# A change to a kernel

A Trainium2 kernel in raw Bass. Each change is traced through the code before it is run; then its result is given, and at the end why.

## The inputs

From the reference program:

~~~python
kernel_name = 'mk_adaln_d4_jaxref_r8_23a7aa'
~~~

The reference program's inputs, by name, type and shape:

~~~text
L0_attn_x: float32 [16, 256, 128]
L0_attn_wqkv: float32 [3072, 128]
L0_attn_wo: float32 [128, 1024]
L0_attn_q_norm_w: float32 [64]
L0_attn_k_norm_w: float32 [64]
L0_ffn_Wg: float32 [8, 128]
L0_ffn_W1: float32 [8, 256, 128]
L0_ffn_b1: float32 [8, 256]
L0_ffn_W2: float32 [8, 256, 128]
L0_ffn_b2: float32 [8, 256]
L0_ffn_W3: float32 [8, 128, 256]
L0_ffn_b3: float32 [8, 128]
L0_c: float32 [16, 128]
L0_wmod: float32 [128, 768]
L1_attn_emb_weight: float32 [32, 16]
L1_attn_qkv_w: float32 [3072, 128]
L1_attn_o_w: float32 [128, 1024]
L1_ffn_Wq: float32 [128, 128]
L1_ffn_bq: float32 [128]
L1_ffn_Wk: float32 [128, 128]
L1_ffn_bk: float32 [128]
L1_ffn_Wv: float32 [128, 128]
L1_ffn_bv: float32 [128]
L1_ffn_Wo: float32 [128, 128]
L1_ffn_bo: float32 [128]
L1_ffn_gW: float32 [128, 8]
L1_ffn_gb: float32 [8]
L1_ffn_W1: float32 [8, 128, 256]
L1_ffn_b1: float32 [8, 256]
L1_ffn_W2: float32 [8, 256, 128]
L1_ffn_b2: float32 [8, 128]
L1_ffn_ln1_g: float32 [128]
L1_ffn_ln1_b: float32 [128]
L1_ffn_ln2_g: float32 [128]
L1_ffn_ln2_b: float32 [128]
L1_c: float32 [16, 128]
L1_wmod: float32 [128, 768]
L2_attn_qw: float16 [128, 128]
L2_attn_kw: float16 [128, 128]
L2_attn_vw: float16 [128, 128]
L2_attn_ow: float16 [128, 128]
L2_ffn_gate_w: float32 [16, 128]
L2_ffn_gate_b: float32 [16]
L2_ffn_We1: float32 [16, 128, 64]
L2_ffn_be1: float32 [16, 64]
L2_ffn_We2: float32 [16, 64, 128]
L2_ffn_be2: float32 [16, 128]
L2_ffn_We3: float32 [16, 128, 64]
L2_ffn_be3: float32 [16, 64]
L2_ffn_ws1: float32 [128, 128]
L2_ffn_bs1: float32 [128]
L2_ffn_ws2: float32 [128, 128]
L2_ffn_bs2: float32 [128]
L2_ffn_ws3: float32 [128, 128]
L2_ffn_bs3: float32 [128]
L2_c: float32 [16, 128]
L2_wmod: float32 [128, 768]
L3_attn_W_qkv: float32 [128, 384]
L3_attn_b_qkv: float32 [384]
L3_attn_W_out: float32 [128, 128]
L3_attn_b_out: float32 [128]
L3_ffn_W_r: float32 [128, 128]
L3_ffn_W_k: float32 [128, 128]
L3_ffn_W_v: float32 [128, 128]
L3_ffn_mu_r: float32 [128]
L3_ffn_mu_k: float32 [128]
L3_c: float32 [16, 128]
L3_wmod: float32 [128, 768]
~~~

## The kernel

This version passes the check below. Parts that the changes do not touch are left out, as marked.

~~~python
import numpy as np
# ... lines 2 to 7 stand in the diff
F16 = mybir.dt.float16
BF16 = mybir.dt.bfloat16
ALU = mybir.AluOpType
ACT = mybir.ActivationFunctionType
AXX = mybir.AxisListType.X
# ... lines 13 to 15 left out
        self.sem, self.n = sem, 0
    def up(self):
        self.n += 1
        return 1
class Bank:
    def __init__(self, t, full, free):
        self.t, self.full, self.free, self.n = t, full, free, 0
    def use(self):
        self.n += 1
        return Use(self.t, self.full, self.free, self.n)
class Use:
    def __init__(self, t, full, free, n):
        self.t, self.full, self.free, self.n, self.before = t, full, free, n, n - 1
@dataclass
class Stage:
    tensor: Callable
    vector: Callable
    scalar: Callable
    gpsimd: Callable
    sync: Callable
@dataclass
class Guest:
    steps: int
    take: Callable
    tensor: Callable
    vector: Callable
    scalar: Callable
    gpsimd: Callable
# ... lines 44 to 49 stand in the diff
    ctx = ExitStack()
    with ctx:
        sem = lambda n: ctx.enter_context(nc.semaphore(n))
        NB = 48960
# ... lines 54 to 56 left out
        BK = [Bank(banks[i], sem(f"full{i}"), sem(f"free{i}")) for i in range(8)]
        top = [0]
        def place(n):
            top[0] = base + n
        def alloc(n):
            o = top[0]
            top[0] += n
            assert top[0] <= NB, top[0]
            return big[:, o:o + n]
        X = alloc(32 * 128).rearrange("p (t c) -> p t c", c=128)
# ... lines 67 to 73 left out
        WA = alloc(4096)
        WF = alloc(6400)
        WM = alloc(768)
        CT = alloc(16)
        MODS = [alloc(4 * 16).rearrange("p (k b) -> p k b", k=4) for _ in range(2)]
        GA = alloc(16 * 256).rearrange("p (b k) -> p b k", b=16)
# ... lines 80 to 101 left out
        ld_wa, ld_wf, ld_wm, ld_wi, ld_tri = (sem(f"ld_{n}") for n in ("wa", "wf", "wm", "wi", "tri"))
        ld_bias, ld_wg = sem("ld_bias"), sem("ld_wg")
        st_table = sem("st_table")
        st_gates, ld_ga, ld_gf = sem("st_gates"), sem("ld_ga"), sem("ld_gf")
        st_out = sem("st_out")
# ... lines 107 to 112 left out
        gated = sem("gated")
# ... lines 114 to 116 left out
        def fence():
# ... lines 118 to 126 left out
            def sync(e):
                for other in "pvag":
                    e.wait_ge(done[other], n)
            return Stage(meet("p"), meet("v"), meet("a"), meet("g"), sync)
        def act(e, o, i, f, bias=0.0, scale=1.0):
            return e.activation(o, i, f, bias=bias, scale=scale)
        def mm(e, o, l, r_, start, stop):
            return e.matmul(o, l, r_, start=start, stop=stop, skip_group_check=True)
        residuals = [0]
        def residual_vector(e, n, tile, y, gcol):
            if n >= 2:
                e.wait_ge(added, n - 1)
            return e.tensor_tensor(TMP[n % 2], y, GA[:, tile // 2, gcol:gcol + 128], ALU.mult)
        def residual_gpsimd(e, n, tile):
            e.tensor_tensor(X[:, tile, :], X[:, tile, :], TMP[n % 2], ALU.add).then_inc(added, 1)
# ... lines 142 to 149 left out
        def rstd_gpsimd(e, own, n, k0, signal):
            e.tensor_scalar(rs[:, k0:k0 + n], mv[:, k0:k0 + n, 1], 1e-5, None, ALU.add).then_inc(own.sem, own.up())
            e.wait_ge(own.sem, own.n)
            e.tensor_tensor(rs[:, k0:k0 + n], rs[:, k0:k0 + n], EPS[:, 0:n], ALU.pow).then_inc(signal, 1)
        def by_places(c):
# ... lines 155 to 157 left out
        class Norm:
# ... lines 159 to 169 left out
            def stats(self, e, c, i0=0, i1=4):
                if self.c0 == 0:
                    e.wait_ge(ld_x[c], 16)
                elif i0 == 0:
                    e.wait_ge(added, self.r0 - 32 + self.ready(c))
                stats_vector(e, self.ov, [X[:, self.tiles(c)[i], :] for i in range(i0, i1)], self.slot(c) + i0, mean_made if i1 == 4 else None)
            def rstd(self, e, c):
                e.wait_ge(mean_made, self.c0 + c + 1)
                rstd_gpsimd(e, self.og, 4, self.slot(c), rstd_made)
            def normed(self, e, c, i0=0, i1=4):
# ... lines 180 to 190 left out
            def turn(self, e, c):
# ... lines 192 to 198 left out
            def modulated(self, e, c, dst):
# ... lines 200 to 209 left out
            def modulated_tiles(self, e, c, dst):
# ... lines 211 to 219 left out
            def wait_made(self, e, c):
                s = self.slots["ln", c]
                e.wait_ge(s.free, s.n)
        def start_up():
            def sync(e):
# ... lines 225 to 231 left out
                for k in range(8):
                    e.dma_start(X[:, 4 * k:4 * k + 4, :], dr["x"][:, 4 * k:4 * k + 4, :]).then_inc(ld_x[k], 16)
# ... lines 234 to 236 left out
                e.dma_start(WF[:, 6144:6312], dr["wf0"][:, 6144:6312]).then_inc(ld_wg, 16)
                e.dma_start(TRI, dr["tri"]).then_inc(ld_tri, 16)
            def vector(e):
                e.wait_ge(ld_small, 16)
                e.tensor_copy(IDB, IDF)
                e.tensor_copy(IDX[:, 0:64], IDF[:, 64:128])
                e.tensor_copy(IDX[:, 64:128], IDF[:, 0:64])
                e.memset(EPS[:, 0:16], -0.5).then_inc(constants_made, 1)
            def tensor(e):
                e.wait_ge(constants_made, 1)
            return Stage(tensor, vector, nothing, tensor, sync)
        class Modulation:
# ... lines 249 to 264 left out
            def scalar(self, e):
                e.wait_ge(ld_wm, 32 * (self.k + 1))
                act(e, self.sc, CT, ACT.Silu).then_inc(silu_made, 1)
            def gate(self, e, dst, tmp, src, u):
                own = self.own
                e.tensor_scalar(tmp, src, 0.0, 2.0, ALU.is_ge, ALU.mult)
                e.tensor_scalar(dst, src, -1.0, 0.25, ALU.mult, ALU.max).then_inc(own.sem, own.up())
# ... lines 272 to 275 left out
            def vector(self, e, ug, uc):
# ... lines 277 to 285 left out
                self.gate(e, self.gr[0:16, :], self.tmp[0:16, :], ug.t[0:16, 0:256], ug).then_inc(gates_made, 1)
            def sync(self, e):
                e.wait_ge(gates_made, self.k + 1)
                e.dma_start(dr["gates"], self.gr[0:16, :]).then_inc(st_gates, 16)
                e.wait_ge(st_gates, 16 * (self.k + 1))
                e.dma_start(GA[:, :, 0:128], dr["gates"][:, 0:128].partition_broadcast(128)).then_inc(ld_ga, 16)
        def second_gates(e, k):
            e.dma_start(GA[:, :, 128:256], dr["gates"][:, 128:256].partition_broadcast(128)).then_inc(ld_gf, 16)
# ... lines 294 to 297 left out
            def tensor(e):
                m.tensor(e, ug, uc)
                e.wait_ge(ld_emb, 32)
                mm(e, ut.t[0:16, :], emb[0:32, :], oh[0:32, :], True, True).then_inc(ut.full, 1)
            def vector(e):
                m.vector(e, ug, uc)
                e.wait_ge(ut.full, ut.n)
                e.tensor_copy(gsb[0:16, :], ut.t[0:16, :]).then_inc(ut.free, 1)
            def sync(e):
                e.wait_ge(ut.free, ut.n)
                e.dma_start(dr["scratch"], gsb[0:16, :]).then_inc(st_table, 16)
                m.sync(e)
                second_gates(e, 0)
# ... lines 311 to 318 left out
        def wide_attention(layer):
            causal = layer == 0
            top[0] = base
            own_v, own_g = Own(sem(f"wide_v{layer}")), Own(sem(f"wide_g{layer}"))
# ... lines 323 to 348 left out
            p0, r0, b0, c0 = 128 * wides[0], residuals[0], 16 * wides[0], 64 * wides[0]
            wides[0] += 1
            residuals[0] += 32
            ring = BK[5:8]
            taken = [0]
            slots = {}
            hosted = not causal
            last = 128 + 2
            guests_at = 120 if causal else 112
            ahead = 2 if causal else 1
            v_at = (2, 3, 4, 7)
            def take(*key, ring=ring):
                slots[key] = ring[taken[0] % len(ring)].use()
                taken[0] += 1
# ... lines 363 to 386 left out
            norm = Norm(own_v, own_g, MODS[layer % 2], 0, slots, r0)
            def hosted_step(i, step):
                first = {1: (0, 2), 2: (2, 5), 3: (5, 8)}.get(i, (0, 0))
                for u in range(*first):
                    step(-1, -1, -1, u)
                if i >= 4:
                    for u in (2 * i - 8, 2 * i - 7):
                        step(-1, 0, 0, u)
            def fill(e, s):
                if s.before:
                    e.wait_ge(s.free, s.before)
                return s.t
            def empty(e, s):
                e.wait_ge(s.full, s.n)
                return s.t
# ... lines 402 to 465 left out
            def scores(e, p):
# ... lines 467 to 474 left out
                bank = [banks[2 * (p % 2) + i] for i in range(2)]
# ... lines 476 to 482 left out
                for qt in range(2):
                    w = 128 if causal and qt == 0 else 256
                    at = 0 if qt == 0 else width - 256
# ... lines 486 to 490 left out
            def turn(e, p):
                e.wait_ge(pair_exped, p0 + p + 1)
                for i in range(2):
                    for blk in range(width // 128):
                        at = width // 128 * i + (blk if causal else 2 * (blk % 2) + blk // 2)
# ... lines 496 to 521 left out
            def tensor_hosted(e, i):
                if i == 0:
                    e.wait_ge(ld_wa, 16 * (layer + 1))
                hosted_step(i, lambda *at: tensor_prepare(e, *at))
# ... lines 526 to 731 left out
            def exps(e, p):
# ... lines 733 to 738 left out
                for qt in range(2):
                    at = 0 if qt == 0 else width - 256
# ... lines 741 to 822 left out
            def gpsimd(e):
                if causal:
                    begun(lambda *at: gpsimd_tick(e, *at))
                for t in range(last):
                    gpsimd_tick(e, t, t // 8 + ahead, t // 8 + 1, t % 8)
                    if 0 <= t - guests_at < guest.steps:
                        guest.gpsimd(e, t - guests_at)
# ... lines 830 to 862 left out
            tail = Guest(4, lambda i: take_tick(128 + left[i], 16, 17, left[i], ring=BK[6:8]),
# ... lines 864 to 867 left out
            _, guest = yield start, tail
# ... lines 869 to 889 left out
        gated_n = [0]
        def keep_top2(e, own, src, n, E, tri, dst, w1, w2):
# ... lines 892 to 898 left out
            at = own.n
# ... lines 900 to 909 left out
        def moe(k, E, X1=None):
            pairs = k == 2
            own, own_g = Own(sem(f"moe_v{k}")), Own(sem(f"moe_g{k}"))
# ... lines 913 to 970 left out
            def take(ring, *key):
                r = rings[ring]
                slots[key] = r[taken[ring] % len(r)].use()
                taken[ring] += 1
# ... lines 975 to 992 left out
            def steps(t):
                c, u = t // nunit, t % nunit
                found = [(c + ahead, p) for p in pieces if at[p] == u and c + ahead < 8]
                if pairs and t >= 9 and u == 2 and c + ahead - 1 < 8:
                    found = [(c + ahead - 1, "spread")] + found
                return found
# ... lines 999 to 1007 left out
            def fill(e, s):
                if s.before:
                    e.wait_ge(s.free, s.before)
                return s.t
            def empty(e, s):
                e.wait_ge(s.full, s.n)
                return s.t
# ... lines 1015 to 1096 left out
            def tensor_hosted(e, i):
                if i == 0:
                    weights_in(e)
                for c, p in hosted_step(i):
                    tensor_piece(e, c, p)
# ... lines 1102 to 1290 left out
            def vector_hosted(e, i):
# ... lines 1292 to 1355 left out
            def scalar_hosted(e, i):
                for c, p in hosted_step(i):
                    scalar_piece(e, c, p)
# ... lines 1359 to 1393 left out
            def gpsimd_hosted(e, i):
                for c, p in hosted_step(i):
                    if p == "stats":
                        norm.rstd(e, c)
# ... lines 1398 to 1437 left out
            def sync_hosted(e):
                if pairs:
                    start.mem_free(e)
                    for c in range(2):
                        sync_spread(e, c)
# ... lines 1443 to 1447 left out
            own_end = Guest(3, nothing, lambda e, i: None, lambda e, i: vector_finish(e, 7, i + 1), lambda e, i: None,
                            lambda e, i: gpsimd_finish(e, 7, i + 1), own_sync) if k == 1 else None
            tail, guest = yield start, own_end
# ... lines 1451 to 1470 left out
            if guest:
# ... lines 1472 to 1475 left out
                def mem_free(e):
                    if pairs:
                        s = slots["v", 6 * nunit + 7, 0]
                        e.wait_ge(s.free, s.n)
                guest.mem_free = mem_free
            yield Stage(tensor, vector, scalar, gpsimd, sync)
        def fill(e, s):
            if s.before:
                e.wait_ge(s.free, s.before)
            return s.t
        def empty(e, s):
            e.wait_ge(s.full, s.n)
            return s.t
# ... lines 1489 to 1522 left out
        scored, maxed, negated = sem("scored"), sem("maxed"), sem("negated")
        scored_t, exped, valued, o_out = sem("scored_t"), sem("exped"), sem("valued"), sem("o_out")
# ... lines 1525 to 1598 left out
        def narrow_attention(k):
            place(stack_top)
            own, own_g = Own(sem(f"narrow_v{k}")), Own(sem(f"narrow_g{k}"))
# ... lines 1602 to 1612 left out
            else:
                w16 = WA[:, 0:384].bitcast(F16)
                W = WA[:, 384:1152]
# ... lines 1616 to 1620 left out
            lag = 8
            p0, h0, v0, o0 = pairs_n[0], negs_n[0], valued_n[0], outs_n[0]
# ... lines 1623 to 1633 left out
            r0 = residuals[0]
            residuals[0] += 32 if causal else 0
            ring = BK[5:8]
            taken = [0]
            slots = {}
            norm = Norm(own, own_g, MODS[k % 2], 2 if k == 1 else 0, slots, r0)
            last = 128 + 9
            guests_at = 126 if k == 1 else 98
            def steps(t):
# ... lines 1643 to 1652 left out
            def hosted_step(i):
# ... lines 1654 to 1666 left out
            def take(*key, ring=ring):
                slots[key] = ring[taken[0] % len(ring)].use()
                taken[0] += 1
# ... lines 1670 to 1676 left out
            def tensor_piece(e, b, p):
                if p == "turn":
                    norm.turn(e, b)
                elif p in ("qk0", "qk1"):
# ... lines 1681 to 1684 left out
                    one, two = ((Wq, Wk) if k == 1 else (Wq, Wqs) if p == "qk0" else (Wk, Wks))
# ... lines 1686 to 1756 left out
            def tensor_hosted(e, i):
                if k == 1 and i == 0:
                    e.wait_ge(ld_wi, 16)
                if k == 2 and i == 3:
                    e.wait_ge(widened, 1)
                for b, piece in hosted_step(i):
                    tensor_piece(e, b, piece)
# ... lines 1764 to 1832 left out
            def vector_piece(e, b, p):
# ... lines 1834 to 1843 left out
                elif p in ("qk0", "qk1"):
# ... lines 1845 to 1851 left out
                    e.tensor_tensor(RT, bk, tab[:, 512 * qk:512 * qk + 512], ALU.mult).then_inc(s.free, 1)
# ... lines 1853 to 1872 left out
            def vector_post(e, step, b):
# ... lines 1874 to 1899 left out
                elif step == "d" and not causal:
                    for qt in range(2):
# ... lines 1902 to 1904 left out
                        e.tensor_scalar(Z[qt], Z[qt], mv[:, i, 0:1], rs[:, i:i + 1], ALU.subtract, ALU.mult).then_inc(z_normed, 1)
            def vector_hosted(e, i):
                if i == 0:
                    if k == 1:
                        e.wait_ge(ld_wi, 16)
                        e.tensor_scalar(bqs, bq, 8.0 ** -0.5, None, ALU.mult).then_inc(bias_scaled, 1)
                    else:
                        e.wait_ge(ld_wa, 64)
                        e.tensor_copy(W, w16).then_inc(widened, 1)
# ... lines 1914 to 1947 left out
            def scalar_hosted(e, i):
                for b, piece in hosted_step(i):
                    if b == 0 and piece == "qk0" and k == 1:
                        start.mem_free(e)
                        e.wait_ge(bias_scaled, 1)
                    scalar_piece(e, b, piece)
            def scalar_post(e, step, b):
                if step == "a":
# ... lines 1956 to 1960 left out
                    act(e, OTB[b % 2], bk[:, 0:256], ACT.Copy).then_inc(s.free, 1)
            def scalar(e):
                for t in range(last):
                    p = t - lag
                    if 0 <= p < 128:
# ... lines 1966 to 1969 left out
                        act(e, PT[p % 4][:, :, 0:width], two[:, :, 0:width], ACT.Exp).then_inc(exped, 1)
                    for g in value_at(t):
                        if g % 2 == 1:
# ... lines 1973 to 1977 left out
                            act(e, OV[b % 2][:, (g // 2) % 2, :], banks[4], ACT.Copy).then_inc(o_out, 1)
                    for h in neg(t):
# ... lines 1980 to 1983 left out
                        act(e, NT[h % 2], bk, ACT.Copy).then_inc(s.free, 1)
# ... lines 1985 to 1992 left out
            def negated_maxima(e, h):
                if causal:
                    e.wait_ge(both_maxed, h + 1)
                else:
                    e.wait_ge(maxed, p0 + 4 * h + 4)
# ... lines 1998 to 2003 left out
            def gpsimd_piece(e, b, p):
                if p == "stats1":
                    norm.rstd(e, b)
                elif p == "split":
                    parts.gpsimd(e, b)
            def gpsimd_hosted(e, i):
                for b, piece in hosted_step(i):
                    gpsimd_piece(e, b, piece)
            def gpsimd_post(e, step, b):
                for qt in range(2):
# ... lines 2014 to 2021 left out
                    elif step == "d" and not causal:
                        zb = Z[qt]
                        e.wait_ge(z_normed, n + 1)
                        e.tensor_tensor(zb, zb, LNW[:, 0:128], ALU.mult).then_inc(own_g.sem, own_g.up())
                        e.wait_ge(own_g.sem, own_g.n)
                        e.tensor_tensor(X1a[:, n, :], zb, LNW[:, 128:256], ALU.add).then_inc(x1_made, 1)
# ... lines 2028 to 2040 left out
            def sync_hosted(e):
                for b in range(2):
                    parts.out(e, b)
                    parts.back(e, b)
            def sync(e):
# ... lines 2046 to 2051 left out
                e.dma_start(WF[:, 0:dr[f"wf{k}"].shape[1]], dr[f"wf{k}"]).then_inc(ld_wf, 16)
                for b in range(2, 16):
# ... lines 2054 to 2059 left out
                    if k == 2 and b == 5:
                        e.wait_ge(gated, 32 * k)
# ... lines 2062 to 2072 left out
            own_end = Guest(4, lambda i: [take(step, b, ring=BK[6:8]) for step, b in own_tail(i) if step != "d"],
                            tail_do(tensor_post), tail_do(vector_post), tail_do(scalar_post), tail_do(gpsimd_post), nothing)
            tail, guest = yield start, own_end
# ... lines 2076 to 2079 left out
            guest.mem_free = lambda e: e.wait_ge(scored_t, p0 + 112)
            settled = [(b, b.n) for b in BK[0:5]] if k == 2 else []
            for t in range(last):
                for h in neg(t):
                    take("neg", h)
                for step, b in posts(t):
                    if step != "d":
                        take(step, b)
                for b, piece in steps(t):
                    take_piece(b, piece)
                if tail_at(t) >= 0:
                    tail.take(tail_at(t))
                if 0 <= t - guests_at < guest.steps:
                    guest.take(t - guests_at)
            yield Stage(tensor, vector, scalar, gpsimd, sync)
        def layer3_attention():
            place(20480)
            own, own_g = Own(sem("layer3_v")), Own(sem("layer3_g"))
            bi = WI[:, 512:643]
            HTF = WA.rearrange("p (i b t) -> p i b t", i=32, b=16)
            YT = X1A.rearrange("p (b t) -> p b t", b=16)
            OV = [alloc(512) for _ in range(2)]
            bqs = bqs1
# ... lines 2103 to 2109 stand in the diff
            parts = Parts(own_g, p0, 4, wait_qk)
            ring = [BK[6], BK[7], BK[5]]
            taken = [0]
            slots = {}
            norm = Norm(own, own_g, MODS[1], 0, slots, residuals[0], two_slots=True, tiles=by_places, same_order=True)
            def steps(t):
                found = [(t // 4 + ahead, p) for at, p, ahead in ((0, "qk", 3), (1, "split", 3), (2, "v", 2))
                         if at == t % 4 and t // 4 + ahead < 16]
                found += [(4 + (t - first) // 4, p) for first, p in ((2, "stats"), (3, "normed"), (5, "ln"))
                          if t >= first and (t - first) % 4 == 0 and (t - first) // 4 < 4]
                return found
            def hosted_step(i):
                found = [(c, p) for c in range(4) for p, at in (("stats", 0), ("normed", 1), ("ln", 3)) if 2 * c + at == i]
                return found + {10: [(0, "qk"), (0, "split")], 11: [(0, "v")], 12: [(1, "qk"), (1, "split")], 13: [(1, "v")],
                                14: [(2, "qk"), (2, "split")]}.get(i, [])
            def posts(t):
                return [(step, (t - late) // 2) for step, late in (("back", 7), ("a", 10), ("c", 11))
                        if t >= late and (t - late) % 2 == 0 and (t - late) // 2 < 32]
            def neg(t):
                return [(t - 3) // 2] if t >= 3 and t % 2 == 1 and (t - 3) // 2 < 32 else []
            def take(*key, ring=ring):
# ... lines 2131 to 2137 stand in the diff
                if p not in ("qk", "v"):
                    return
                if p == "qk" and g in (0, 8):
                    norm.wait_made(e, 3 if g == 0 else 7)
                s = slots[p, g]
                bk = fill(e, s)
# ... lines 2144 to 2154 left out
            def scores(e, u):
# ... lines 2156 to 2158 left out
                if u >= 1:
                    e.wait_ge(maxed, p0 + u)
# ... lines 2161 to 2169 left out
            def scores_t(e, u):
# ... lines 2171 to 2175 left out
                if u >= 1:
                    e.wait_ge(exped, p0 + u)
# ... lines 2178 to 2186 left out
            def value(e, u):
# ... lines 2188 to 2191 left out
                if half == 0 and it >= 1:
                    e.wait_ge(o_out, o0 + it)
                e.wait_ge(exped, p0 + u + 1)
# ... lines 2195 to 2205 left out
            def tensor_hosted(e, i):
                if i == 0:
                    e.wait_ge(ld_wi, 48)
                for g, p in hosted_step(i):
                    tensor_piece(e, g, p)
# ... lines 2211 to 2217 left out
            def tensor(e):
                for bank, n in settled:
                    e.wait_ge(bank.free, n)
                for t in range(last):
                    if t == 3:
                        e.wait_ge(gated, 96)
# ... lines 2224 to 2229 left out
                    for it in neg(t):
                        s = slots["neg", it]
                        e.wait_ge(negated, h0 + it + 1)
                        bk = fill(e, s)[:, 0:64].bitcast(BF16)
                        e.transpose(bk, MP[it % 2][:, 0:128], IDB).then_inc(s.full, 1)
                    for step, it in posts(t):
                        s = slots[step, it]
                        if step == "back":
                            e.wait_ge(o_out, o0 + it + 1)
                            bk = fill(e, s)
# ... lines 2240 to 2242 left out
                        elif step == "a":
                            v = slots["back", it]
                            e.wait_ge(v.free, v.n)
                            e.transpose(fill(e, s)[:, 0:128], OSN[it % 2], IDF).then_inc(s.full, 1)
                        else:
                            a = slots["a", it]
                            e.wait_ge(a.free, a.n)
                            mm(e, fill(e, s)[:, 0:128], Wo, OTB[it % 2][:, 0:128], True, True).then_inc(s.full, 1)
                    for g, p in steps(t):
# ... lines 2252 to 2259 stand in the diff
                if half == 0 and it >= 2:
                    e.wait_ge(negated, h0 + it - 1)
                m = MX[it % 2][:, 0:16].rearrange("p (e h j) -> p e h j", e=2, h=2)[:, :, half, :]
                e.tensor_reduce(m, PALL[:, 0:1024].rearrange("p (e j k) -> p e j k", e=2, j=4), AXX, ALU.max,
                                negate=True).then_inc(maxed, 1)
            def vector_piece(e, g, p):
                if p == "stats":
                    norm.stats(e, g)
                elif p == "normed":
                    norm.normed(e, g)
# ... lines 2270 to 2272 left out
                bk = empty(e, s)
                if p == "qk":
                    e.wait_ge(q_out, g + 1)
                    e.tensor_scalar(QKB[g % 2][:, 256:512], bk[:, 256:512], bi[:, 1:2], None, ALU.add).then_inc(s.free, 1)
# ... lines 2277 to 2283 left out
            def vector_post(e, step, it):
# ... lines 2285 to 2290 left out
                elif step == "c":
                    s = slots[step, it]
                    bk = empty(e, s)
                    e.scalar_tensor_tensor(out=YT[:, :, 8 * it:8 * it + 8],
                                           in0=bk[:, 0:128].rearrange("p (b t) -> p b t", b=16), scalar=bi[:, 2:3],
                                           in1=GT.unsqueeze(2).to_broadcast([128, 16, 8]),
                                           op0=ALU.add, op1=ALU.mult).then_inc(s.free, 1)
            def vector_hosted(e, i):
                if i == 0:
                    e.wait_ge(ld_wi, 48)
                    e.tensor_scalar(bqs, bi[:, 0:1], 8.0 ** -0.5, None, ALU.mult).then_inc(bias_scaled, 1)
                    ones_vector(e)
                for g, p in hosted_step(i):
                    vector_piece(e, g, p)
            def vector_y(e, c):
                s = slots["y", c]
                bk = empty(e, s)
                xs = X[:, 8 * (c % 4):8 * (c % 4) + 8, :].rearrange("p (i h) c -> p i h c", h=2)[:, :, c // 4, :]
                e.tensor_tensor(xs, xs, bk[:, :].rearrange("p (i c) -> p i c", i=4), ALU.add).then_inc(s.free, 1)
            def vector(e):
                pads_vector(e, True)
                for t in range(last):
                    if t < 64:
                        rowmax(e, t)
                    if t:
                        for step, it in posts(t - 1):
                            vector_post(e, step, it)
                        for g, p in steps(t - 1):
# ... lines 2319 to 2326 stand in the diff
                if p == "ln":
                    turned_back(e, g)
                if p != "qk":
                    return
                s = slots[p, g]
                bk = empty(e, s)
# ... lines 2333 to 2335 left out
            def scalar_hosted(e, i):
                for g, p in hosted_step(i):
                    if g == 0 and p == "qk":
                        start.mem_free(e)
                        e.wait_ge(bias_scaled, 1)
                    scalar_piece(e, g, p)
            def scalar(e):
                for t in range(last):
                    u = t - lag
                    if 0 <= u < 64:
# ... lines 2346 to 2348 left out
                        act(e, PT[u % 4], PALL[:, 1024:2048].rearrange("p (e x) -> p e x", e=2), ACT.Exp).then_inc(exped, 1)
                    for it in neg(t):
                        s = slots["neg", it]
                        bk = empty(e, s)[:, 0:64].bitcast(BF16)
                        if it >= 2:
                            e.wait_ge(scored_t, p0 + 2 * (it - 1))
                        act(e, NT[it % 2][:, 0:128], bk, ACT.Copy).then_inc(s.free, 1)
                    for u in values_at(t)[1:]:
# ... lines 2357 to 2361 left out
                        act(e, OV[it % 2], banks[4], ACT.Copy).then_inc(o_out, 1)
                    for step, it in posts(t):
                        if step == "a":
                            s = slots["a", it]
                            bk = empty(e, s)
                            if it >= 2:
                                v = slots["c", it - 2]
                                e.wait_ge(v.full, v.n)
# ... lines 2370 to 2375 stand in the diff
                elif p == "stats":
                    norm.rstd(e, g)
            def gpsimd_hosted(e, i):
                for g, p in hosted_step(i):
                    gpsimd_piece(e, g, p)
            def gpsimd(e):
                e.wait_ge(pads_made, 3)
                for t in range(last):
                    if t >= 2 and t % 2 == 0 and t // 2 - 1 < 32:
                        it = t // 2 - 1
                        e.wait_ge(maxed, p0 + 2 * it + 2)
                        if it >= 2:
                            s = slots["neg", it - 2]
                            e.wait_ge(s.full, s.n)
                        n = MP[it % 2][:, 0:128].rearrange("p (e x) -> p e x", e=2)[:, :, 0:16]
# ... lines 2391 to 2396 stand in the diff
                parts.out(e, 1)
                e.wait_ge(summed, 64)
                parts.back(e, 1)
                parts.out(e, 2)
            def sync(e):
                for g in range(3, 16):
                    parts.out(e, g)
                    parts.back(e, g - 1)
                    if g == 6:
                        e.wait_ge(gated, 96)
# ... lines 2407 to 2415 stand in the diff
                for it in neg(t):
                    take("neg", it)
                for step, it in posts(t):
                    take(step, it)
                for g, p in steps(t):
                    if p in ("qk", "v", "ln"):
# ... lines 2422 to 2550 stand in the diff
            e.dma_start(WI, dr["wi"]).then_inc(ld_wi, 16)
            e.dma_start(CT, dr["c1"]).then_inc(ld_wm, 16)
            e.dma_start(WM, dr["wmod1"]).then_inc(ld_wm, 16)
# ... lines 2554 to 2564 stand in the diff
        ends = [next(part) for part in parts]
# ... lines 2566 to 2573 stand in the diff
            for part in plan:
                part.sync(e)
        @block.tensor
        def _(e):
            for part in plan:
                part.tensor(e)
        @block.vector
        def _(e):
            for part in plan:
                part.vector(e)
        @block.scalar
        def _(e):
            for part in plan:
                part.scalar(e)
        @block.gpsimd
        def _(e):
            for part in plan:
# ... lines 2591 to 2658 left out
    up = lambda w: w.transpose(2, 0, 1).reshape(128, -1)
# ... lines 2660 to 2703 left out
~~~

## The check

Each version is built for the chip and then run in the instruction-level simulator with its race detector on. The run must end, and the outputs must be finite and agree with the reference within bounds. A version can fail by a data race, a semaphore race, a deadlock, NaN or inf, wrong values, a read of memory that it has not written, or a refusal by the build. The simulator fills memory that was never written with NaN and refuses most reads of bytes that still belong to an earlier tile. The race detector takes semaphore waits and drains, with what follows from them, as order. Queue order serves between TensorE's matmuls and transposes, except in the row-tile case below; on another engine it does not order a compute instruction's write after an earlier compute instruction's read, whatever the distance. It also counts as data races, when nothing orders them, two engines on one PSUM bank and 32-partition quadrant, reads included; two matmuls from different row tiles of one tiling mode into one bank and quadrant; and two Pool instructions in which different Q7 cores both read or both write the same 16 partitions, the cores being counted from each operand's start partition. A wait on an engine's compute instruction covers its earlier compute instructions. Most reads of SBUF or PSUM bytes last written under another tensor's name are refused, padding included.

## Change 1, to the kernel above

~~~diff
--- before.py
+++ after.py
@@ -2,6 +2,7 @@
 import concourse.bass as bass
 from concourse import mybir
 from contextlib import ExitStack
+from itertools import cycle
 from dataclasses import dataclass
 from typing import Callable
 F32 = mybir.dt.float32
@@ -44,6 +45,8 @@
     sync: Callable
     ht_free: Callable = None
     mem_free: Callable = None
+    x_ready: Callable = None
+    bank: Callable = None
 def nothing(e):
     return None
 def program(nc, dr, out, stages=STAGES):
@@ -2103,7 +2106,7 @@
             bias_scaled, q_out = sem("bias_scaled3"), sem("q_out3")
             Wq, Wk, Wv, Wo = (WI[:, 128 * i:128 * i + 128] for i in range(4))
             p0, h0, v0, o0 = pairs_n[0], negs_n[0], valued_n[0], outs_n[0]
-            lag, last = 4, 64 + 13
+            lag, last, guests_at = 4, 64 + 13, 44
             def wait_qk(e, g):
                 s = slots["qk", g]
                 e.wait_ge(s.free, s.n)
@@ -2131,7 +2134,7 @@
                 slots[key] = ring[taken[0] % len(ring)].use()
                 taken[0] += 1
             def y_at(t):
-                return [(t - 46) // 3] if t >= 46 and (t - 46) % 3 == 0 and (t - 46) // 3 < 4 else []
+                return [(t - 44) // 6] if t >= 44 and (t - 44) % 6 == 0 and (t - 44) // 6 < 4 else []
             def tensor_piece(e, g, p):
                 if p == "ln":
                     norm.turn(e, g)
@@ -2252,8 +2255,8 @@
                         tensor_piece(e, g, p)
                     for c in y_at(t):
                         tensor_y(e, c)
-                for c in range(4, 8):
-                    tensor_y(e, c)
+                    if 0 <= t - guests_at < guest.steps:
+                        guest.tensor(e, t - guests_at)
             def rowmax(e, u):
                 it, half = u // 2, u % 2
                 e.wait_ge(scored, p0 + u + 1)
@@ -2319,8 +2322,8 @@
                             vector_piece(e, g, p)
                         for c in y_at(t - 1):
                             vector_y(e, c)
-                for c in range(4, 8):
-                    vector_y(e, c)
+                        if 0 <= t - 1 - guests_at < guest.steps:
+                            guest.vector(e, t - 1 - guests_at)
             def turned_back(e, c):
                 norm.modulated_tiles(e, c, lambda i: HTF[:, 16 * (c // 4):16 * (c // 4) + 16, by_places(c)[i] // 2, :])
             def scalar_piece(e, g, p):
@@ -2370,6 +2373,8 @@
                             act(e, OTB[it % 2][:, 0:128], bk[:, 0:128], ACT.Copy).then_inc(s.free, 1)
                     for g, p in steps(t):
                         scalar_piece(e, g, p)
+                    if 0 <= t - guests_at < guest.steps:
+                        guest.scalar(e, t - guests_at)
             def gpsimd_piece(e, g, p):
                 if p == "split":
                     parts.gpsimd(e, g)
@@ -2391,6 +2396,8 @@
                         negate(e, own_g, MX[it % 2][:, 0:16].rearrange("p (e j) -> p e j", e=2), n.rearrange("p e (j a) -> p e j a", a=2))
                     for g, p in steps(t):
                         gpsimd_piece(e, g, p)
+                    if 0 <= t - guests_at < guest.steps:
+                        guest.gpsimd(e, t - guests_at)
             def sync_hosted(e):
                 parts.out(e, 0)
                 parts.back(e, 0)
@@ -2407,9 +2414,23 @@
                         second_gates(e, 3)
                         e.dma_start(WF[:, 0:dr["wf3"].shape[1]], dr["wf3"]).then_inc(ld_wf, 16)
                 parts.back(e, 15)
+                guest.sync(e)
             start = Guest(15, lambda i: [take(p, g, ring=BK[6:8]) for g, p in hosted_step(i) if p in ("qk", "v", "ln")],
                           tensor_hosted, vector_hosted, scalar_hosted, gpsimd_hosted, sync_hosted)
-            yield start, None
+            own_end = Guest(4, lambda i: take("y", 4 + i, ring=BK[5:8]), lambda e, i: tensor_y(e, 4 + i), lambda e, i: vector_y(e, 4 + i),
+                            lambda e, i: None, lambda e, i: None, nothing)
+            _, guest = yield start, own_end
+            def x_ready(e, c):
+                s = slots["y", c]
+                e.wait_ge(s.free, s.n)
+            def mem_free(e):
+                e.wait_ge(maxed, p0 + 64)
+                e.wait_ge(exped, p0 + 64)
+                e.wait_ge(o_out, o0 + 32)
+            def bank():
+                taken[0] += 1
+                return ring[(taken[0] - 1) % 3].use()
+            guest.x_ready, guest.mem_free, guest.bank = x_ready, mem_free, bank
             settled = [(b, b.n) for b in BK[0:4]]
             taken[0] = 0
             for t in range(last):
@@ -2422,129 +2443,170 @@
                         take(p, g)
                 for c in y_at(t):
                     take("y", c)
-            for c in range(4, 8):
-                take("y", c)
+                if 0 <= t - guests_at < guest.steps:
+                    guest.take(t - guests_at)
             yield Stage(tensor, vector, scalar, gpsimd, sync)
         def layer3_mix():
-            place(0)
             own, own_g = Own(sem("mix_v")), Own(sem("mix_g"))
             WR, WK, WV = (WF[:, 128 * i:128 * i + 128] for i in range(3))
-            mu = WF[:, 384:386]
-            om = alloc(2)
-            HP = [alloc(514).rearrange("p (b t) -> p b t", b=2) for _ in range(2)]
-            XR, XK, KA, RR = ([alloc(512) for _ in range(2)] for _ in range(4))
-            mix_made, squared, padded = sem("mix_made"), sem("squared"), sem("padded")
-            r0, d0 = residuals[0], gated_n[0]
-            residuals[0] += 32
-            gated_n[0] += 32
+            mu, om = WF[:, 384:386], WF[:, 386:388]
+            WR1, WR0, WK1, WK0 = (WF[:, 512 + 128 * i:640 + 128 * i] for i in range(4))
+            HP = [WF[:, 1024 + 516 * i:1540 + 516 * i].rearrange("p (i t) -> p i t", i=4) for i in range(4)]
+            KA = [WF[:, 3088 + 512 * i:3600 + 512 * i] for i in range(2)]
+            RR = [WF[:, 4112 + 512 * i:4624 + 512 * i] for i in range(2)]
+            squared, opened, padded, shares_made, folded = (sem(n) for n in ("squared", "opened", "padded", "shares_made", "folded"))
+            weighted, mixed = sem("weighted"), sem("mixed")
+            r0 = residuals[0]
             slots = {}
-            m_n, b_n = [0], [0]
-            norm = Norm(own, own_g, MODS[1], 2, slots, r0, two_slots=True)
-            v2 = lambda a: a.rearrange("p (b t) -> p b t", b=2)
-            def take_b(*key):
-                slots[key] = BK[b_n[0] % 6].use()
-                b_n[0] += 1
+            norm = Norm(own, own_g, MODS[1], 2, slots, r0, two_slots=True, tiles=by_places, same_order=True)
+            v4 = lambda a: a.rearrange("p (i c) -> p i c", i=4)
+            def places_of(a, c):
+                return a[:, 8 * (c % 4):8 * (c % 4) + 8, :].rearrange("p (i h) c -> p i h c", h=2)[:, :, c // 4, :]
+            def hosted_step(i):
+                pieces = (("stats", 0), ("rstd", 1), ("normed", 2), ("ln", 4), ("key", 6), ("gate", 8), ("val", 10), ("add", 11))
+                return [(c, p) for c in range(4) for p, at in pieces if 6 * c + at == i]
+            def steps(t):
+                return [(c, p) for late, p in ((0, "stats"), (0, "rstd"), (1, "ln"), (2, "val"), (2, "add"), (0, "normed"), (1, "key"), (1, "gate"))
+                        for c in (4 + t - late,) if 4 <= c < 8]
+            def take(c, p, bank):
+                if p in ("ln", "key", "gate", "val"):
+                    slots[p, c] = bank()
+            def tensor_piece(e, c, p):
+                if p == "ln":
+                    norm.turn(e, c)
+                if p not in ("key", "gate", "val"):
+                    return
+                s = slots[p, c]
+                if p == "val":
+                    e.wait_ge(squared, c + 1)
+                    bk = fill(e, s)
+                    for i in range(4):
+                        x = mm(e, bk[:, 128 * i:128 * i + 128], KA[c % 2][:, 128 * i:128 * i + 128], WV, True, True)
+                    x.then_inc(s.full, 1)
+                    return
+                if c == 0 and p == "key":
+                    e.wait_ge(folded, 4)
+                norm.wait_made(e, c)
+                bk, h = fill(e, s), HP[c % 4]
+                if p == "key":
+                    if c < 4:
+                        e.wait_ge(padded, 1)
+                    else:
+                        e.wait_ge(opened, c - 3)
+                    mm(e, v4(bk), WK1, h[:, :, 1:129], True, False)
+                    mm(e, v4(bk), WK0, h[:, :, 0:128], False, True).then_inc(s.full, 1)
+                else:
+                    for i in range(4):
+                        mm(e, bk[:, 128 * i:128 * i + 128], h[:, i, 1:129], WR1, True, False)
+                        x = mm(e, bk[:, 128 * i:128 * i + 128], h[:, i, 0:128], WR0, False, True)
+                    x.then_inc(s.full, 1)
+            def vector_piece(e, c, p, ready):
+                if p == "stats":
+                    ready(e, c)
+                    norm.stats(e, c)
+                elif p == "normed":
+                    norm.normed(e, c)
+                elif p == "val":
+                    s, g = slots["val", c], slots["gate", c]
+                    e.wait_ge(g.free, g.n)
+                    bk = empty(e, s)
+                    e.tensor_tensor(RR[c % 2], RR[c % 2], bk[:, :], ALU.mult).then_inc(s.free, 1)
+            def scalar_piece(e, c, p):
+                if p == "ln":
+                    norm.modulated_tiles(e, c, lambda i: HP[c % 4][:, i, 1:129])
+                elif p == "key":
+                    s = slots["key", c]
+                    bk = empty(e, s)
+                    if c >= 2:
+                        v = slots["val", c - 2]
+                        e.wait_ge(v.full, v.n)
+                    act(e, KA[c % 2], bk[:, :], ACT.Relu).then_inc(s.free, 1)
+                    e.wait_ge(s.free, s.n)
+                    act(e, KA[c % 2], KA[c % 2], ACT.Square).then_inc(squared, 1)
+                elif p == "gate":
+                    s = slots["gate", c]
+                    bk = empty(e, s)
+                    if c >= 2:
+                        e.wait_ge(mixed, c - 1)
+                    act(e, RR[c % 2], bk[:, :], ACT.Sigmoid).then_inc(s.free, 1)
+                    if c < 4:
+                        act(e, HP[c][:, :, 0:1], HP[c][:, :, 128:129], ACT.Copy).then_inc(opened, 1)
+            def gpsimd_piece(e, c, p):
+                if p == "rstd":
+                    norm.rstd(e, c)
+                elif p == "add":
+                    s, r, xs = slots["val", c], v4(RR[c % 2]), places_of(X, c)
+                    if c == 0:
+                        e.wait_ge(ld_gf, 64)
+                    e.wait_ge(s.free, s.n)
+                    e.tensor_tensor(r, r, GA[:, 4 * (c % 4):4 * (c % 4) + 4, 128:256], ALU.mult).then_inc(weighted, 1)
+                    e.wait_ge(weighted, c + 1)
+                    e.tensor_tensor(xs, xs, r, ALU.add).then_inc(mixed, 1)
+            def store(e, c):
+                e.wait_ge(mixed, c + 1)
+                e.dma_start(places_of(out, c), places_of(X, c)).then_inc(st_out, 16)
+            def tensor_hosted(e, i):
+                for c, p in hosted_step(i):
+                    tensor_piece(e, c, p)
+            def vector_hosted(e, i):
+                if i == 0:
+                    e.wait_ge(ld_wf, 64)
+                    e.tensor_scalar(om, mu, -1.0, 1.0, ALU.mult, ALU.add).then_inc(shares_made, 1)
+                    for h in HP:
+                        x = e.memset(h[:, :, 0:1], 0.0)
+                    x.then_inc(padded, 1)
+                for c, p in hosted_step(i):
+                    vector_piece(e, c, p, start.x_ready)
+            def scalar_hosted(e, i):
+                for c, p in hosted_step(i):
+                    scalar_piece(e, c, p)
+            def gpsimd_hosted(e, i):
+                for c, p in hosted_step(i):
+                    gpsimd_piece(e, c, p)
+                if i == 1:
+                    e.wait_ge(shares_made, 1)
+                    for j, W, one, rest in ((0, WR, WR1, WR0), (1, WK, WK1, WK0)):
+                        e.tensor_scalar(one, W, mu[:, j:j + 1], None, ALU.mult).then_inc(folded, 1)
+                        e.tensor_scalar(rest, W, om[:, j:j + 1], None, ALU.mult).then_inc(folded, 1)
+            def sync_hosted(e):
+                for c in range(4):
+                    store(e, c)
             def tensor(e):
-                e.wait_ge(ld_wf, 64)
-                for t in range(12):
-                    c = t - 4
-                    if 0 <= c < 8:
-                        s = slots["val", c]
-                        e.wait_ge(squared, c + 1)
-                        bk = fill(e, s)
-                        for i in range(4):
-                            x = mm(e, bk[:, 128 * i:128 * i + 128], KA[c % 2][:, 128 * i:128 * i + 128], WV, True, True)
-                        x.then_inc(s.full, 1)
-                    c = t - 3
-                    if 0 <= c < 8:
-                        s = slots["key", c]
-                        e.wait_ge(mix_made, 2 * c + 1)
-                        mm(e, fill(e, s)[:, :], WK, XK[c % 2], True, True).then_inc(s.full, 1)
-                        s = slots["gate", c]
-                        e.wait_ge(mix_made, 2 * c + 2)
-                        bk = fill(e, s)
-                        for i in range(4):
-                            x = mm(e, bk[:, 128 * i:128 * i + 128], XR[c % 2][:, 128 * i:128 * i + 128], WR, True, True)
-                        x.then_inc(s.full, 1)
-                    c = t - 1
-                    if 0 <= c < 8:
-                        norm.turn(e, c)
+                for t in range(6):
+                    if t < 4:
+                        tail.tensor(e, t)
+                    if t == 0:
+                        start.mem_free(e)
+                    for c, p in steps(t):
+                        tensor_piece(e, c, p)
             def vector(e):
-                e.wait_ge(ld_wf, 64)
-                e.tensor_scalar(om, mu, -1.0, 1.0, ALU.mult, ALU.add).then_inc(own.sem, own.up())
-                for i in range(2):
-                    x = e.memset(HP[i][:, :, 0:1], 0.0)
-                x.then_inc(padded, 1)
-                for t in range(12):
-                    c = t - 4
-                    if 0 <= c < 8:
-                        s, g = slots["val", c], slots["gate", c]
-                        e.wait_ge(g.free, g.n)
-                        bk = empty(e, s)
-                        e.tensor_tensor(RR[c % 2], RR[c % 2], bk[:, :], ALU.mult).then_inc(s.free, 1)
-                        e.wait_ge(s.free, s.n)
-                        for i in range(4):
-                            n = r0 + 4 * c + i
-                            residual_vector(e, n, 4 * c + i, RR[c % 2][:, 128 * i:128 * i + 128], 128).then_inc(gated, 1)
-                    c = t - 1
-                    if 0 <= c < 8:
-                        norm.normed(e, c)
-                    c = t - 2
-                    if 0 <= c < 8:
-                        norm.wait_made(e, c)
-                        if c >= 2:
-                            s = slots["val", c - 2]
-                            e.wait_ge(s.full, s.n)
-                        for j, D in ((1, XK), (0, XR)):
-                            e.tensor_scalar(v2(D[c % 2]), HP[c % 2][:, :, 0:256], om[:, j:j + 1], None, ALU.mult).then_inc(own.sem, own.up())
-                            e.wait_ge(own.sem, own.n)
-                            e.scalar_tensor_tensor(out=v2(D[c % 2]), in0=HP[c % 2][:, :, 1:257], scalar=mu[:, j:j + 1],
-                                                   in1=v2(D[c % 2]), op0=ALU.mult, op1=ALU.add).then_inc(mix_made, 1)
-                    if t < 8:
-                        norm.stats(e, t)
+                for t in range(6):
+                    if t < 4:
+                        tail.vector(e, t)
+                    for c, p in steps(t):
+                        vector_piece(e, c, p, start.x_ready)
             def scalar(e):
-                e.wait_ge(padded, 1)
-                for t in range(12):
-                    c = t - 3
-                    if 0 <= c < 8:
-                        s = slots["key", c]
-                        bk = empty(e, s)
-                        if c >= 2:
-                            v = slots["val", c - 2]
-                            e.wait_ge(v.full, v.n)
-                        act(e, KA[c % 2], bk[:, :], ACT.Relu).then_inc(s.free, 1)
-                        e.wait_ge(s.free, s.n)
-                        act(e, KA[c % 2], KA[c % 2], ACT.Square).then_inc(squared, 1)
-                        s = slots["gate", c]
-                        bk = empty(e, s)
-                        if c >= 2:
-                            e.wait_ge(gated, d0 + 4 * (c - 1))
-                        act(e, RR[c % 2], bk[:, :], ACT.Sigmoid).then_inc(s.free, 1)
-                    c = t - 1
-                    if 0 <= c < 8:
-                        if c >= 2:
-                            e.wait_ge(mix_made, 2 * (c - 1))
-                        norm.modulated(e, c, lambda n: HP[c % 2][:, n, 1:257])
+                for t in range(6):
+                    for c, p in steps(t):
+                        scalar_piece(e, c, p)
             def gpsimd(e):
-                for t in range(12):
-                    c = t - 4
-                    if 0 <= c < 8:
-                        for i in range(4):
-                            e.wait_ge(gated, d0 + 4 * c + i + 1)
-                            residual_gpsimd(e, r0 + 4 * c + i, 4 * c + i)
-                    if t < 8:
-                        norm.rstd(e, t)
-            yield None, None
-            for t in range(12):
-                if 0 <= t - 4 < 8:
-                    take_b("val", t - 4)
-                if 0 <= t - 3 < 8:
-                    take_b("key", t - 3)
-                    take_b("gate", t - 3)
-                if 0 <= t - 1 < 8:
-                    slots["ln", t - 1] = BK[6 + m_n[0] % 2].use()
-                    m_n[0] += 1
-            yield Stage(tensor, vector, scalar, gpsimd, nothing)
+                for t in range(6):
+                    for c, p in steps(t):
+                        gpsimd_piece(e, c, p)
+            def sync(e):
+                for c in range(4, 8):
+                    store(e, c)
+                e.wait_ge(st_out, 128)
+            ring = cycle(BK[0:5])
+            start = Guest(30, lambda i: [take(c, p, start.bank) for c, p in hosted_step(i)],
+                          tensor_hosted, vector_hosted, scalar_hosted, gpsimd_hosted, sync_hosted)
+            tail, _ = yield start, None
+            for t in range(6):
+                if t < 4:
+                    tail.take(t)
+                for c, p in steps(t):
+                    take(c, p, lambda: next(ring).use())
+            yield Stage(tensor, vector, scalar, gpsimd, sync)
         def next_weights(e):
             e.wait_ge(st_table, 16)
             e.dma_start(WA[:, 0:4096], dr["wa1"]).then_inc(ld_wa, 16)
@@ -2554,11 +2616,6 @@
             e.dma_start(FLIP, dr["flip"]).then_inc(ld_bias, 16)
             e.dma_start(big[:, raw_at:raw_at + 6144].rearrange("p (h m) -> p h m", h=16),
                         bass.AP(dr["scratch"].tensor, 0, [[1, 128], [512, 16], [1, 384]])).then_inc(ld_bias, 16)
-        def store():
-            def sync(e):
-                e.dma_start(out, X).then_inc(st_out, 16)
-                e.wait_ge(st_out, 16)
-            return Stage(nothing, nothing, nothing, nothing, sync)
         first = first_modulation()
         parts = [wide_attention(0), moe(0, 8), wide_attention(1), narrow_attention(1),
                  moe(1, 8, X1A.rearrange("p (t c) -> p t c", c=128)), narrow_attention(2), moe(2, 16), layer3_attention(), layer3_mix()]
@@ -2566,8 +2623,7 @@
         starts, tails = [s for s, _ in ends[1:]] + [None], [None] + [t for _, t in ends]
         wide0, moe0, wide1, narrow1, moe1, narrow2, moe2, attention3, mix = (
             part.send(beside) for part, *beside in zip(parts, tails, starts))
-        plan = [start_up(), first, fence(), wide0, moe0, wide1, narrow1, moe1, narrow2, moe2, attention3, fence(), mix,
-                fence(), store()]
+        plan = [start_up(), first, fence(), wide0, moe0, wide1, narrow1, moe1, narrow2, moe2, attention3, mix]
         block = ctx.enter_context(nc.Block())
         @block.sync
         def _(e):
~~~

### Trace

1. Hunks in order.
 - `cycle` import and two `Guest` fields, `x_ready` and `bank`.
 - Layer-3 attention gets `guests_at = 44`. `y_at` moves from 46, 49, 52, 55 to 44, 50, 56, 62.
 - The trailing y loops on TensorE and VectorE give way to guest calls on TensorE, VectorE, ScalarE, GpSimd and sync.
 - Attention yields `own_end` (y 4..7 on BK[5:8]) and sets `x_ready`, `mem_free` and `bank`.
 - `layer3_mix` is rewritten: buffers in WF columns 386 to 5136, shift mixing folded into weights, chunks 0..3 hosted in attention, chunks 4..7 in its own loop on BK[0:5], with piecewise stores.
 - `store()` and two fences leave the plan.

2. Space in WF. HP is four of 516 from 1024 to 3088, which is `i=4` by 129 columns. KA ends at 4112 and RR at 5136; folded weights sit at 512..1024. `WA`/`WF` come from `alloc(6400)`, so all fit.
 WF held moe 2's weights, and `wf3` is loaded after `e.wait_ge(gated, 96)`. VectorE waits `ld_wf, 64` before `om` and the pads. GpSimd waits `shares_made`, TensorE waits `folded, 4`, and ScalarE's first HP write follows stats, rstd, normed and turn. Every new write therefore follows the load.

3. Algebra. The old code gave om·previous + mu·current, with j=1 for the key and j=0 for the gate. The new code scales rows of WR by `mu[:, 0:1]` and `om[:, 0:1]`, and of WK by column 1. `h[:, :, 1:129]` meets WK1/WR1 and `0:128` meets WK0/WR0. The contraction is over partitions, so per-partition scaling is the right one.

4. Pads and halves. Chunks 0..3 are first halves, with column 0 zero (`padded`). For c<4 the gate piece copies column 128 to column 0 and increments `opened`; key 4 waits `opened` 1, key 7 waits 4.
 Does the copy overtake readers of column 0? ScalarE has waited for the gate bank's `full`, after both key and gate matmuls. Its source column was made before those matmuls, through `norm.wait_made`.

5. Could ln 4..7 on ScalarE overwrite column 128 while its own earlier copy still reads it? ScalarE's queue does not order that.
 Turn 4 follows TensorE's val 1, which waits `squared` 2; that increment (hosted step 12) is later than copy 0 (step 8). Ln 5 and 6 are covered likewise by `squared` 3 or 4. Copy 3 is at step 26, after squared 4 at step 24. TensorE's val 4, at t=2, waits `squared` 5, and turn 7 is at t=4. The wait covers copy 3, so no race.

6. PSUM accumulation. The gate opens four start/stop pairs in one bank. The Trainium skill's PSUM page states that a first matmul clears the bank's written bits but no data. Each pair closes before the next opens, so nothing is lost. The key uses one pair over 512 columns. `v4(bk)` calls `rearrange` on the bank itself; the definition of `banks` is left out, though `banks[4]` goes directly to `act` as an operand.

7. Bank order in the hosted part. Takes run neg, posts, steps, y, guest; TensorE issues in the same order. Does one iteration exceed three banks and wait for a VectorE consumer that only runs in the next iteration?
 Odd t takes neg, back, c: three. Guest pieces ln (48, 54, 60, 66), key (50, 56, 62, 68), gate (52, 58, 64, 70), val (54, 60, 66, 72) are all even.
 t=44: a, qk, y. t=48: a, qk, ln. t=50: a, v, y, key: four, and key reuses the bank of a. t=54: a, v, val, ln: four, ln reusing a.
 Bank a is freed by ScalarE at the same t (`act(e, OTB...)`), before its steps and guest. No cycle. At t=51 neg reuses v's bank, freed in VectorE loop 51 after rowmax 51; whether scores 51 precede neg is in omitted lines, yet neg 45 had to wait for such a VectorE-freed bank no differently.

8. y at t=44 needs tokens 0..127, so "c" of it=15, at t=41, evacuated in VectorE loop 42. The bank is taken later, so no wait points forward. y 4..7 need it=31 at t=73; they run after t=76.

9. Cross-engine order in the host. VectorE loop 45 does y 0 then `stats` 0, whose `x_ready` waits y 0's `free`. GpSimd does rstd at t=45, VectorE normed in loop 47, turn at t=48, key at 50. Middle: val 0 at 54, freed in VectorE loop 55, add on GpSimd at 55; negation at 56 feeds neg at 57. Last: add 3 is step 29, t=73, inside 77. No backward dependency.

10. RR and KA. ScalarE gate c≥2 waits `mixed` c-1, which is add c-2. VectorE waits the gate's `free`, GpSimd waits val's `free` and then its own `weighted`. KA c≥2 waits val c-2's `full`. `ld_gf` 64 guards GA's columns; four `second_gates` calls make 64.

11. Removed fence before mix. Mix's banks 0..4 were scored into outside the Bank protocol. `mem_free` waits `maxed` p0+64, `exped` p0+64 and `o_out` o0+32: every VectorE and ScalarE read of banks 0..4 by the 64 units. The tail y at t=0 uses BK[5:8] only. `own_end` indexes that ring in another rotation, but each Use carries its own `before`.

12. Mix's own loop. Per t there are ln(3+t), val(2+t), key(3+t), gate(3+t) over five banks, taken in TensorE's order. Turn at t needs normed from t-1; val needs `squared` from t-1; gate needs `mixed` from an earlier t. Val 7 and add 7 fall at t=5, the last of `range(6)`. No cycle.

13. Stores. Each waits `mixed` c+1; eight times 16 is 128, the only wait. The X places are disjoint, and stats and normed reads precede val's `free` on VectorE. Norm counters run in order, as attention's norm finishes near t=20; its internals are left out.

14. No fault stands. The riskiest access is ScalarE's rewrite of HP for chunks 4..7, closed by `e.wait_ge(squared, c + 1)` ahead of the turns. Residual doubt lies in omitted Norm buffers and in lines such as `banks`. The forecast is a pass.

Verdict before the run: it passes the check (chance of passing: 77 in 100).

### Result

The version passed the check. It also gave the right result on a Trainium2 chip.

## Why change 1 passed

A near version deadlocked:

~~~text
DeadlockException: Deadlock detected!
simulate(): machine quiescent with 15 timeline(s) still parked — deadlock:
  Core 0: PE is stuck at I-25304 (Matmult, kernel.py:137): opened (Sem241) is 4 and must be >= 5. Everything found on this core that adds to it has run; ACT I-43058 (Activation, kernel.py:135) is the last in program order.
  Core 0: ACT is stuck at I-43107 (EventSemaphore, just before kernel.py:135): full3 (Sem106) is 138 and must be >= 139. PE I-25305 (Matmult, kernel.py:137) would add 1, but comes 1 instruction after I-25304, where PE is stuck.
[cut]
~~~

From that version to this one:

~~~diff
--- before.py
+++ after.py
@@ -2490,8 +2490,8 @@
                 bk, h = fill(e, s), HP[c % 4]
                 if p == "key":
-                    if c == 0:
+                    if c < 4:
                         e.wait_ge(padded, 1)
                     else:
-                        e.wait_ge(opened, max(0, c - 3) + 1)
+                        e.wait_ge(opened, c - 3)
                     mm(e, v4(bk), WK1, h[:, :, 1:129], True, False)
                     mm(e, v4(bk), WK0, h[:, :, 0:128], False, True).then_inc(s.full, 1)
~~~

The place where the near version broke was the count on `opened`. Only the gate pieces of chunks 0 to 3 add to it (`if c < 4`), so it ends at 4. Key piece c of chunks 4 to 7 reads column 0 of `HP[c % 4]`, the last token that chunk c-4 left there. That is copy number c-3, so `e.wait_ge(opened, c - 3)` asks for 1, 2, 3 and 4: enough for each, and all attainable. Chunks 0 to 3 read the zero column and need only `padded`.

The near version asked `max(0, c - 3) + 1`, which is 2, 3, 4 and 5 for chunks 4 to 7. Only the last cannot be met. The message agrees: PE is stuck at I-25304 with `opened` at 4, needing 5, and everything that adds to it has run. This is likely the first matmul of key 7. I-25305 is likely its second, which carries the `full` increment, so ACT at I-43107 waits for `full3` to reach 139. For chunks 1 to 3 the near version asked `opened` for 1, met by gate 0 at hosted step 8 before key 1 at step 12, so that part did not block.

The deciding rule, that a wait may not exceed the increments issued, comes from the code and the message.

The trace in hindsight. Step 4 decided it: increments only for c<4, "key 4 waits `opened` 1, key 7 waits 4". Step 5 adds that the later HP rewrites follow the copies.

Step 2 is wrong that both `WA` and `WF` come from `alloc(6400)`: `WA` is `alloc(4096)`. The new buffers lie in `WF` alone, so the conclusion that they fit stands.

Step 7 is false in "neg 45 had to wait for such a VectorE-freed bank". At t=44 the takes are a, qk and y, so neg at t=45 gets the bank of a, which ScalarE frees at t=44. Neg at t=51 does get v's bank, so the comparison closed nothing; the lines ordering scores against neg are left out.

The pass settles that doubt for the simulated run, and those about `v4(bk)` and the Norm internals, which steps 6, 13 and 14 left to omitted lines.

To carry over. When a semaphore is raised by only some chunks and waited on by later ones, list the increments and the value asked at the last trip; the wait should equal the number of the copy it reads and never exceed the total.
